# A change to a kernel

A Trainium2 kernel in raw Bass. Each change is traced through the code before it is run; then its result is given, and at the end why.

## The inputs

From the reference program:

~~~python
kernel_name = 'mk_macaron_d1_jaxref_r8_4761d8'
_drawn_inputs = setup_inputs
def setup_inputs(seed: int=0):
    np.random.seed(seed)
    _w = jnp.asarray
    def _L0_attn_setup():
        import jax, jax.numpy as jnp
        import numpy as np
        B, S, D = (2, 256, 256)
        H = 16
        HD = D // H
        key = jax.random.key(seed)
        ks = jax.random.split(key, 6)
        s = 1.0 / np.sqrt(D)
        return {'inputs': jax.random.normal(ks[0], (B, S, D), dtype=jnp.float32), 'w_q': jax.random.normal(ks[1], (D, D), dtype=jnp.float32) * s, 'w_k': jax.random.normal(ks[2], (D, D), dtype=jnp.float32) * s, 'w_v': jax.random.normal(ks[3], (D, D), dtype=jnp.float32) * s, 'w_o': jax.random.normal(ks[4], (D, D), dtype=jnp.float32) * s, 'b_o': jax.random.normal(ks[5], (D,), dtype=jnp.float32) * 0.02}
    _L0_attn_in = _L0_attn_setup()
    def _L0_ffn_setup():
        import jax, jax.numpy as jnp
        import numpy as np
        NUM_EXPERTS = 8
        TOP_K = 2
        key = jax.random.key(seed)
        ks = jax.random.split(key, 5)
        B, L, D, H = (2, 256, 256, 512)
        return {'layer_input': jax.random.normal(ks[0], (B, L, D), jnp.float32), 'router_weight': jax.random.normal(ks[1], (NUM_EXPERTS, D), jnp.float32) * 0.02, 'w_in': jax.random.normal(ks[2], (NUM_EXPERTS, 2 * H, D), jnp.float32) * 0.02, 'w_out': jax.random.normal(ks[3], (NUM_EXPERTS, D, H), jnp.float32) * 0.02, 'bias': jax.random.normal(ks[4], (D,), jnp.float32) * 0.02}
    _L0_ffn_in = _L0_ffn_setup()
    _d = {'L0_attn_inputs': _L0_attn_in['inputs'], 'L0_attn_w_q': _L0_attn_in['w_q'], 'L0_attn_w_k': _L0_attn_in['w_k'], 'L0_attn_w_v': _L0_attn_in['w_v'], 'L0_attn_w_o': _L0_attn_in['w_o'], 'L0_attn_b_o': _L0_attn_in['b_o'], 'L0_ffn_router_weight': _L0_ffn_in['router_weight'], 'L0_ffn_w_in': _L0_ffn_in['w_in'], 'L0_ffn_w_out': _L0_ffn_in['w_out'], 'L0_ffn_bias': _L0_ffn_in['bias']}
    _x0 = _d['L0_attn_inputs']
    _d['L0_attn_inputs'] = jax.random.normal(jax.random.fold_in(jax.random.key(seed), 1), (4, 256, 256), dtype=_x0.dtype)
    del _x0
    return _d
def setup_inputs(seed=0):
    import zlib
    import numpy as np
    out = dict(_drawn_inputs(seed))
    spreads = {}
    factors = {'L0_attn_b_o': 2.732,
     'L0_ffn_router_weight': 3.912,
     'L0_ffn_w_in': 3.387,
     'L0_ffn_w_out': 3.394}
    for name, (base, spread) in spreads.items():
        noise = np.random.default_rng([zlib.crc32(name.encode()), seed]).standard_normal(out[name].shape)
        drawn = base * np.exp(spread * noise) if base else spread * noise
        out[name] = jnp.asarray(drawn.astype(out[name].dtype))
    for name, factor in factors.items():
        out[name] = (out[name] * factor).astype(out[name].dtype)
    return out
~~~

## The kernel

This version passes the check below. Parts that the changes do not touch are left out, as marked.

~~~python
from contextlib import ExitStack
import numpy as np
import concourse.bass as bass
from concourse import mybir
ALU = mybir.AluOpType
ACT = mybir.ActivationFunctionType
F32 = mybir.dt.float32
F16 = mybir.dt.float16
BF16 = mybir.dt.bfloat16
I32 = mybir.dt.int32
U32 = mybir.dt.uint32
F32R = mybir.dt.float32r
AX_X = mybir.AxisListType.X
P = 128
BATCH, SEQ, D = 4, 256, 256
T = BATCH * SEQ
TILES = T // P
DK = D // P
E, TOPK, H = 8, 2, 512
HK = H // P
HEADS, HD = 16, 16
HPC = P // HD
HPAIRS = HEADS // 2
CPAIRS = HPC // 2
SLAG = 2
BLOCKS = (TOPK * T + E * (P - 1)) // P
EVEN, ODD = (BLOCKS + 1) // 2, BLOCKS // 2
LAST = 2
SCATTERED = BLOCKS - LAST
S_EVEN, S_ODD = (SCATTERED + 1) // 2, SCATTERED // 2
ACC_BANK = (5, 7, 3, 2)
PE_ROWS = (((1, 1), (2, 1), (3, 1), (3, 0)), ((1, 1), (2, 1), (3, 1)))
DVE_ROWS = tuple(tuple((i, k) for i in range(T // P // 2) for k in range(TOPK) if (i, k) not in rows) for rows in PE_ROWS)
PAIRS = TOPK * TILES
NEG = -1.0e30
AHEAD = 4
TURN_AFTER = 5
FULL = TOPK * T // P
PEELED = 3
LOOPED = (BLOCKS - 2 - PEELED) // 2
AFTER = PEELED + 2 * LOOPED
STAGES = 3
CONSTS = 20
IDENT_CONSTS = 3
KSLOTS = 2
P_SCALE = 2.0 ** 15
VBANK = (3, 4, 5, 6, 5, 6, 5, 6)
VALUES = {1: (0, 4), 3: (4, 6), 4: (6, 8)}
THIRDS = {3: (0, 4), 4: (4, 6), 5: (6, 8)}
VSLOTS = 4
LBANK = (3, 2)
CHUNK_STEP = (0, 3)
SUM_STEP, OUT_STEP = 5, 6
POOL_LEAD = 1
WARM_START, WARM_RANKS, WARM_PLAN, WARM_GATED = 12, (0, 6), (8, 6), (0, 0)
TPAIRS = TILES // 2
EPS = 1e-5
def build(nc, x_in, wq_in, wk_in, wv_in, wo_in, bo_in, wr_in, win_in, wout_in, bias_in, out):
    with ExitStack() as ctx:
        def sb(name, shape, dt=F32):
            return ctx.enter_context(nc.sbuf_tensor(name, shape, dt))
        def sem(name):
            return ctx.enter_context(nc.semaphore(name))
        bank = [ctx.enter_context(nc.psum_tensor(f"bank{i}", [P, 512], F32)) for i in range(8)]
        gate_dram = nc.dram_tensor("gate_scratch", (TOPK * T, 1), F32, kind="Internal").ap()
        xn_dram = nc.dram_tensor("xn_scratch", (T, D), F32, kind="Internal").ap()
        y_dram = nc.dram_tensor("y_scratch", (TOPK * T + BLOCKS * P, D), F32, kind="Internal").ap()
        w_hi = sb("w_hi", [P, E, DK, 2 * H], F32R)
        w_lo = sb("w_lo", [P, E, DK, 2 * H], F32R)
        with ExitStack() as room:
            slot_hot = [room.enter_context(nc.sbuf_tensor(f"slot_hot{k}", [P, TILES, P], F32R)) for k in range(LAST)]
        with ExitStack() as room:
            def room_sb(name, shape, dt=F32):
                return room.enter_context(nc.sbuf_tensor(name, shape, dt))
            wq, wk, wv, wo = [room_sb(name, [P, DK, D]) for name in ("wq", "wk", "wv", "wo")]
            v = room_sb("v", [P, TILES, HEADS, 3 * HD], BF16)
            v_rest = [room_sb(f"v_rest{u}", [P, HEADS, HD]) for u in range(VSLOTS)]
            with ExitStack() as inner_room:
                k_head = [inner_room.enter_context(nc.sbuf_tensor(f"k_head{u}", [P, 2, 2, SEQ], F32R)) for u in range(KSLOTS)]
            xnT_late = room_sb("xnT_late", [P, DK, T])
        w_out = sb("w_out", [P, E, HK, D])
        ctxT = wv
        xT_hi = [sb(f"xT_hi{u}", [P, DK, P], F32R) for u in range(2)]
        xT_lo = [sb(f"xT_lo{u}", [P, DK, P], F32R) for u in range(2)]
        q_hi, q_lo = xT_hi, xT_lo
        with ExitStack() as room:
            pT_hi = [room_sb(f"pT_hi{u}", [P, 3, P], F16) for u in range(4)]
            pT_lo = [room_sb(f"pT_lo{u}", [P, 3, P], F16) for u in range(4)]
            ctxv = room_sb("ctxv", [P, 2, HEADS, HD])
            room_sb("xnT_place", [P, DK, T])
            probs = [room_sb(f"probs{u}", [P, 2, 3, P]) for u in range(2)]
            k_hi = room_sb("k_hi", [P, DK, SEQ], F32R)
            k_lo = room_sb("k_lo", [P, DK, SEQ], F32R)
        with ExitStack() as room:
            room_sb("block_place", [P, 2 * 2 * D + 2 * H])
            gT_hi = room_sb("gT_hi", [P, HK, P], F32R)
            gT_lo = room_sb("gT_lo", [P, HK, P], F32R)
            wo_hi = [room_sb(f"wo_hi{u}", [P, HK, D], F32R) for u in range(2)]
            wo_lo = room_sb("wo_lo", [P, HK, D], F32R)
            gated_last = [room_sb(f"gated_last{part}", [P, D], F32R) for part in range(2)]
        with ExitStack() as room:
            gated_before = [room_sb("gated_before0", [P, D], F32R), room_sb("y_place", [P, D]),
# ... lines 103 to 140 left out
        before = sb("before", [P, P], F16)
        ones = sb("ones", [P, P], F16)
        col = sb("col", [P, P])
        block_edge = sb("block_edge", [P, E])
# ... lines 145 to 189 left out
        row_sum = placed[:, :, :, :].rearrange("p k i e -> p (k i e)")\
            .rearrange("p (b q h) -> p b q h", b=BATCH, q=2)
        inv_sum = sb("inv_sum", [P, 2, HEADS])
        x_loaded = [sem(f"x_loaded{i}") for i in range(TPAIRS)]
# ... lines 194 to 271 left out
        pv_done = sem("pv_done")
        inv_ready = sem("inv_ready")
        ctx_summed = sem("ctx_summed")
# ... lines 275 to 277 left out
        o_done = sem("o_done")
        attn_added = sem("attn_added")
        stats_done = sem("stats_done")
        block = ctx.enter_context(nc.Block())
        def after_first(f, j, n):
            return f or not isinstance(j, int) or j >= n
        def y_bank(j):
            return 1 if isinstance(j, int) and j == BLOCKS - 1 else 6
        def reach(eng, signal, count):
            if not isinstance(count, int) or count > 0:
                eng.wait_ge(signal, count)
        def sweep(eng, step):
            step(0, False, True)
            with eng.Fori(1, BATCH) as b:
                step(b, True, True)
            step(BATCH, True, False)
        def divide(eng, b):
            eng.wait_ge(inv_ready, b)
            eng.wait_ge(ctx_summed, b * 2)
            for qt in range(2):
                ins = eng.tensor_tensor(ctxv[:, qt, :, :], ctxv[:, qt, :, :],
                                        bc(inv_sum[:, qt, :], 2, [P, HEADS, HD]), ALU.mult)
            ins.then_inc(ctx_ready, 1)
        def bc(ap, axis, shape):
            return ap.unsqueeze(axis).to_broadcast(shape)
        x_rows = x_in.rearrange("b (j p) d -> p (b j) d", p=P)
# ... lines 304 to 313 left out
            def load_w_out(e):
                sp.dma_start(w_out[:, e, :, :], wout_in[e].rearrange("(k p) n -> p k n", p=P)).then_inc(wout_loaded[e], 16)
            def pass_on_w_out(f, experts=range(E)):
                for e in experts:
                    sp.wait_ge(wout_loaded[e], 16 * (f + 1))
                    sp.sem_inc(wout_ready)
            def split(e):
                sp.wait_ge(w_hi_ready, e + 1)
                sp.wait_ge(w_lo_front, e + 1)
                sp.wait_ge(w_lo_back, e + 1)
# ... lines 324 to 369 left out
        def _(pool):
            steps = [0]
            def then(ins):
                steps[0] += 1
                ins.then_inc(const_step, 1)
                pool.wait_ge(const_step, steps[0])
            def iota(t, pattern, base, mult):
                then(pool.iota(t, pattern, base=base, channel_multiplier=mult, allow_small_or_imprecise_dtypes=True))
            def select(t, pattern, base, mult, op, fill):
                then(pool.affine_select(out=t, in_=t, pattern=pattern, compare_op=op, fill=fill, base=base,
                                        channel_multiplier=mult))
            def inverse_root(phase, first=0, pairs=1):
                pool.wait_ge(var_ready, TPAIRS * phase + first + pairs)
                some = slice(2 * first, 2 * (first + pairs))
                pool.tensor_tensor(rstd[:, some], var_eps[:, some], minus_half[:, some], ALU.pow).then_inc(rstd_ready, pairs)
            then(pool.memset(ones[:, :], 1.0))
            then(pool.memset(ident[:, :], 0.0))
            select(ident[:, :], [[-1, P]], 0, 1, ALU.not_equal, 1.0)
# ... lines 388 to 410 left out
            def split_back(e):
                pool.wait_ge(w_hi_ready, e + 1)
                pool.tensor_tensor(w_lo[:, e, 1, :], stage[e % STAGES][:, 1, :], w_hi[:, e, 1, :].bitcast(F32),
                                   ALU.subtract).then_inc(w_lo_back, 1)
            def add_bias(phase, b):
                pool.wait_ge(xn_ready, TILES * (phase + 1))
                pool.tensor_tensor(x[:, :, :], x[:, :, :], bc(b[:, :], 1, [P, TILES, D]), ALU.add)\
                    .then_inc(bias_added, 1)
            def gather(f, j):
# ... lines 420 to 449 left out
            def ffn(f):
                if f == 0:
                    for e in range(TURN_AFTER):
                        split_back(e)
                pool.wait_ge(plan_ready, f + 1)
                pool.wait_ge(xn_stored, 16 * (f + 1))
                if f:
                    for i in range(TPAIRS):
                        pool.wait_ge(y_loaded[i], 16 * TOPK)
                for j in range(AHEAD):
                    if f == 0 and j == 2:
                        split_back(TURN_AFTER)
                    elif f == 0 and j == 3:
                        for e in range(TURN_AFTER + 1, E):
                            split_back(e)
                    gather(f, j)
                zero_rows(f)
                for j in range(SCATTERED):
                    if j + AHEAD < BLOCKS:
                        gather(f, j + AHEAD)
                    scatter(f, j)
                    if j == 6:
                        if f == 0:
                            pool.wait_ge(bias_loaded, 32)
                            then(pool.tensor_scalar(bias_half[:, :], bias_half[:, :], 0.5, None, ALU.mult))
                        add_bias(2 * f, bias_half)
                    elif j == SCATTERED // 2:
                        gather_gates(f)
                    elif j == SCATTERED // 2 + 2:
                        pool.wait_ge(gates_gathered, 16 * LAST * (f + 1))
                        pool.tensor_tensor(slot_gate[:, :], slot_gate[:, :], live[:, :], ALU.mult).then_inc(slot_gate_ready, 1)
                    half = j - (SCATTERED - 2 * LAST)
                    if half >= 0:
                        mark_tokens(f, half // 2, half % 2)
# ... lines 484 to 501 left out
            def step(b, old, new):
                for s in range(HPAIRS):
                    if old if s < SLAG else new:
                        mask_keys(b, s)
                    if old and new and s == SUM_STEP + POOL_LEAD:
                        divide(pool, b)
                    if s in THIRDS and not old:
                        for t in range(*THIRDS[s]):
                            pool.wait_ge(v_second_ready, t + 1)
                            pool.tensor_tensor(v[:, t, :, 2 * HD:3 * HD], v_rest[t % VSLOTS][:, :, :], v[:, t, :, HD:2 * HD],
                                               ALU.subtract).then_inc(v_ready, 1)
# ... lines 513 to 517 left out
        def _(act):
            def turn_out(phase, pairs=range(TPAIRS)):
                to = xnT_late if phase == 2 else xnT
                for pair in pairs:
                    act.wait_ge(xnT_in_psum, 4 * phase + pair + 1)
                    act.activation(to[:, :, pair * 256:(pair + 1) * 256],
                                   bank[pair % 2][:, :].rearrange("p (k t) -> p k t", k=DK), ACT.Copy)\
                        .then_inc(xnT_ready, 1)
            def scale_rows(f):
                for i, k in PE_ROWS[f]:
                    act.wait_ge(y_loaded[i], 16 * TOPK * (f + 1))
                    for t in (2 * i, 2 * i + 1):
                        ins = act.activation(y_in[:, t, k, :], y_in[:, t, k, :], ACT.Copy, scale=gate[:, k, t:t + 1])
                    ins.then_inc(y_scaled, 1)
            def split_front(e):
                act.wait_ge(stage_loaded[e % STAGES], 16 * (e // STAGES + 1))
                act.activation(w_hi[:, e, :, :], stage[e % STAGES][:, :, :], ACT.Copy).then_inc(w_hi_ready, 1)
# ... lines 535 to 558 left out
            def copy_y(f, j, u, scatters_before):
                act.wait_ge(y_done, f * BLOCKS + j + 1)
                if not isinstance(scatters_before, int) or scatters_before:
                    act.wait_ge(scattered[u], scatters_before * 16)
                if isinstance(j, int) and j == 1:
                    act.wait_ge(rows_zeroed, 16 * LAST * (f + 1))
                act.activation(y[u][:, :], bank[6][:, 0:D], ACT.Copy).then_inc(y_copied, 1)
            def gate_y(f, j):
                act.wait_ge(y_done, f * BLOCKS + j + 1)
                act.wait_ge(slot_gate_ready, f + 1)
                k = j - SCATTERED
                act.activation(gated_rows[k][0][:, :], bank[y_bank(j)][:, 0:D], ACT.Copy, scale=slot_gate[:, k:k + 1])\
                    .then_inc(gated_hi_ready, 1)
            def ffn(f):
                if f == 0:
                    turn_out(0, range(TPAIRS - 1))
                    split_front(0)
                act.wait_ge(xn_ready, TILES * (2 * f + 1))
                act.dma_start(xn_rows, (xn_late if f else xn)[:, :, :]).then_inc(xn_stored, 16)
                turn_out(2 * f, (TPAIRS - 1,))
                if f == 0:
                    for e in range(1, STAGES):
                        split_front(e)
                act.wait_ge(gap_ready, f + 1)
                act.activation(e1[:, :], gap[:, :], ACT.Exp).then_inc(e1_ready, 1)
                act.activation(unread[:, :], gap[:, :], ACT.Silu)
                base = (S_EVEN * f, S_ODD * f)
                if f == 0:
                    for e in range(STAGES, TURN_AFTER + 1):
                        split_front(e)
                copy_xT(f, 0, 0)
                if f == 0:
                    for e in range(TURN_AFTER + 1, E):
                        split_front(e)
                silu(f, 0, 0)
                copy_xT(f, 1, 1)
                act.wait_ge(plan_ready, f + 1)
                split_out(f, 0, 0)
                def body(j, u, of_parity, silu_next=True, copy_next=True):
                    if silu_next:
                        silu(f, j + 1, 1 - u)
                    copy_gT(f, j)
                    if silu_next:
                        split_out(f, j + 1, 1 - u)
                    if copy_next:
                        copy_xT(f, j + 2, u)
                    if isinstance(j, int) and j >= SCATTERED:
                        gate_y(f, j)
                    else:
                        copy_y(f, j, u, of_parity + base[u])
                for j in range(PEELED):
                    body(j, j % 2, j // 2)
                with act.Fori(0, LOOPED) as i:
                    for u in range(2):
                        body(i * 2 + (PEELED + u), (PEELED + u) % 2, i + (PEELED + u) // 2)
                for j in range(AFTER, BLOCKS):
                    body(j, j % 2, j // 2, j + 1 < BLOCKS, j + 2 < BLOCKS)
            ffn(0)
            scale_rows(0)
            act.activation(e1[:, :], gap[:, :], ACT.Exp)
            turn_out(1)
            act.wait_ge(x_added, TILES)
            def chunk(b, c):
                act.wait_ge(qk_done, b * DK + (c + 1))
                reach(act, head_scored, b * HPAIRS + (CPAIRS * (c + 1) - HPAIRS))
                act.activation(k_hi[:, c, :], bank[7][:, SEQ:2 * SEQ], ACT.Copy).then_inc(k_hi_ready, 1)
                act.activation(q_hi[c][:, :, :], bank[7][:, 0:SEQ].rearrange("p (q t) -> p q t", q=2), ACT.Copy,
                               scale=1.0 / SEQ ** 0.5).then_inc(qk_hi_ready, 1)
            def exps(b, s, tail):
                g = b * HPAIRS + (s - SLAG)
                p, u = (s - SLAG) % HPAIRS, s % 2
                batch = b if s >= SLAG else b - 1
                if tail:
                    act.wait_ge(tail_max_done, g + 1)
                    reach(act, probsT_done, g * 2 - 2)
                    for hh in range(2):
                        h = 2 * p + hh
                        act.activation(probs[u][:, hh, 1:3, :],
                                       bank[u][:, hh * SEQ:(hh + 1) * SEQ].rearrange("p (k t) -> p k t", k=2), ACT.Exp,
                                       bias=neg_max[u][:, 1, hh:hh + 1],
                                       accum_out=row_sum[:, bass.ds(batch, 1), 1, h:h + 1]).then_inc(tail_probs_ready, 1)
                    return
                act.wait_ge(head_max_done, g + 1)
                for hh in range(2):
                    h = 2 * p + hh
                    act.activation(probs[u][:, hh, 0, :], bank[2][:, P * hh:P * (hh + 1)], ACT.Exp,
                                   bias=neg_max[u][:, 0, hh:hh + 1],
                                   accum_out=row_sum[:, bass.ds(batch, 1), 0, h:h + 1]).then_inc(head_probs_ready, 1)
            def high(b, s):
                g = b * HPAIRS + (s - SLAG - 1)
                for hh in range(2):
                    act.wait_ge(probsT_done, g * 2 + (hh + 1))
                    reach(act, pv_done, g * 2 + (hh - 3))
                    act.activation(pT_hi[(s - 1) % 2 * 2 + hh][:, :, :],
                                   bank[3 + hh][:, 0:3 * P].rearrange("p (k t) -> p k t", k=3),
                                   ACT.Copy, scale=P_SCALE).then_inc(pT_hi_ready, 1)
            def step(b, old, new):
                for s in range(HPAIRS):
                    if not new and s == SUM_STEP:
                        turn_out(2, range(TPAIRS - 2))
                    if old and s == OUT_STEP:
                        act.wait_ge(ctxT_done, b)
                        act.activation(ctxT[:, :, :], bank[7][:, :].rearrange("p (k t) -> p k t", k=DK), ACT.Copy,
                                       scale=1.0 / P_SCALE).then_inc(ctxT_ready, 1)
                        if not new:
                            turn_out(2, (TPAIRS - 2,))
                    if old if s < SLAG else new:
                        exps(b, s, True)
                    if new and s in CHUNK_STEP:
                        chunk(b, CHUNK_STEP.index(s))
                    if old if s < SLAG else new:
                        exps(b, s, False)
                    if s in VALUES and not old:
                        first, last = VALUES[s]
                        for t in range(first, last + 1):
                            if t < last:
                                act.wait_ge(v_done, t + 1)
                                act.activation(v[:, t, :, 0:HD],
                                               bank[VBANK[t]][:, 0:D].rearrange("p (h d) -> p h d", h=HEADS),
                                               ACT.Copy).then_inc(v_first_ready, 1)
                            if t > first:
                                act.wait_ge(v_rest_ready, t)
                                act.activation(v[:, t - 1, :, HD:2 * HD], v_rest[(t - 1) % VSLOTS][:, :, :], ACT.Copy)\
                                    .then_inc(v_second_ready, 1)
                    if old if s < SLAG + 1 else new:
                        high(b, s)
            sweep(act, step)
            ffn(1)
            scale_rows(1)
        @block.vector
        def _(dve):
            steps = [0]
            def mark(ins):
                steps[0] += 1
                ins.then_inc(route_step, 1)
                return steps[0]
            def then(ins):
                dve.wait_ge(route_step, mark(ins))
            def measure(phase, i):
                two = slice(2 * i, 2 * i + 2)
                if phase == 0:
                    dve.wait_ge(x_loaded[i], 16)
                dve.bn_stats(stats[:, 2 * i, :], x[:, 2 * i, :])
                then(dve.bn_stats(stats[:, 2 * i + 1, :], x[:, 2 * i + 1, :]))
                dve.bn_aggr(mv[:, 2 * i, :], stats[:, 2 * i, :])
                then(dve.bn_aggr(mv[:, 2 * i + 1, :], stats[:, 2 * i + 1, :]))
                dve.tensor_scalar(var_eps[:, two], mv[:, two, 1], EPS, None, ALU.add).then_inc(var_ready, 1)
            def scale(phase, i):
                to = xn_late if phase == 2 else xn
                dve.wait_ge(rstd_ready, TPAIRS * phase + i + 1)
                for t in (2 * i, 2 * i + 1):
                    dve.tensor_scalar(to[:, t, :], x[:, t, :], mv[:, t, 0:1], rstd[:, t:t + 1], ALU.subtract, ALU.mult)\
                        .then_inc(xn_ready, 1)
            def normalise(phase):
                for i in range(TPAIRS + 1):
                    if i < TPAIRS:
                        measure(phase, i)
                    if i >= 1:
                        scale(phase, i - 1)
            def split_low(e):
                dve.wait_ge(w_hi_ready, e + 1)
                dve.tensor_tensor(w_lo[:, e, 0, :], stage[e % STAGES][:, 0, :], w_hi[:, e, 0, :].bitcast(F32),
                                  ALU.subtract).then_inc(w_lo_front, 1)
            def route(f):
# ... lines 723 to 747 left out
                dve.wait_ge(ranks_done, f + 1)
                placed_at = mark(dve.tensor_tensor(placed[:, :, :, :], choice[:, :, :, :], bc(ranks, 1, both), ALU.mult))
                over_at = mark(dve.tensor_tensor(over_edge[:, :, :], bc(bank[6][:, 0:E], 2, [P, E, E]),
                                                 bc(block_edge[:, :], 1, [P, E, E]), ALU.is_gt))
                dve.wait_ge(route_step, placed_at)
                rank_at = mark(dve.tensor_reduce(rank[:, :].rearrange("p (k i) -> p k i", k=TOPK), placed[:, :, :, :],
# ... lines 754 to 759 left out
                over_at = mark(dve.tensor_tensor(over_edge[:, :, :], expert_before[:, :, :],
                                                 bc(n_blocks[:, :], 1, [P, E, E]), ALU.mult))
                dve.wait_ge(route_step, rank_at)
                dve.tensor_scalar(blk_i[:, :], rank_i[:, :], P.bit_length() - 1, None, ALU.logical_shift_right)
# ... lines 764 to 766 left out
                def one_hot_rows(q):
                    shape = [P, q.stop - q.start, P]
                    return mark(dve.tensor_tensor(row_hot[:, q, :], bc(row_i[:, q], 2, shape), bc(col[:, :], 1, shape),
                                                  ALU.is_equal))
                dve.wait_ge(route_step, row_at)
# ... lines 772 to 786 left out
                dve.wait_ge(route_step, end_at)
                past_at = mark(dve.tensor_tensor(past[:, :, :], bc(end_block[:, :], 1, [P, BLOCKS, E]),
                                                 bc(block_no[:, :], 2, [P, BLOCKS, E]), ALU.is_le))
                dve.wait_ge(route_step, block_at)
                then(dve.tensor_tensor(blk_hot[:, :, :], bc(block_of[:, :], 2, [P, PAIRS, BLOCKS]),
                                       bc(block_no[:, :], 1, [P, PAIRS, BLOCKS]), ALU.is_equal))
                dve.tensor_tensor(blk_pair[:, :, :], blk_hot[:, :, :], bc(pair_id[:, :], 2, [P, PAIRS, BLOCKS]), ALU.mult)\
                    .then_inc(hot_ready, 1)
                dve.wait_ge(route_step, past_at)
# ... lines 796 to 815 left out
                each = [P, LAST, TILES]
                then(dve.tensor_tensor(slot_token[:, :, :], bc(gather_row[:, SCATTERED:BLOCKS], 2, each),
                                       bc(tile_edge[:, :], 1, each), ALU.subtract))
                dve.tensor_tensor(gate_row[:, :], gate_p[:, :], gate_q[:, :], ALU.bitwise_or).then_inc(slots_ready, 1)
            def copy_xT_low(f, j, u):
# ... lines 821 to 825 left out
            def expert(j):
                return dve.value_load(block_expert[0:1, bass.ds(j, 1)], min_val=0, max_val=E - 1)
# ... lines 828 to 833 left out
            def copy_gT_low(f, j):
                dve.wait_ge(gT_hi_ready, f * BLOCKS + j + 1)
                dve.tensor_tensor(gT_lo[:, :, :], bank[4][:, :].rearrange("p (c t) -> p c t", c=HK),
                                  gT_hi[:, :, :].bitcast(F32), ALU.subtract).then_inc(gT_lo_ready, 1)
# ... lines 838 to 864 left out
            def settle_all(f):
                settle(f, 0)
                for i in range(TPAIRS):
# ... lines 868 to 876 left out
                    if f == 0:
# ... lines 878 to 881 left out
                        if i >= 1:
                            scale(1, i - 1)
                        dve.wait_ge(route_step, measured)
                        dve.tensor_scalar(var_eps[:, two], mv[:, two, 1], EPS, None, ALU.add).then_inc(var_ready, 1)
                if f == 0:
                    scale(1, TPAIRS - 1)
            def ffn(f):
                route(f)
                if f == 0:
                    split_low(TURN_AFTER)
                copy_xT_low(f, 0, 0)
                if f == 0:
                    for e in range(TURN_AFTER + 1, E):
                        split_low(e)
                copy_xT_low(f, 1, 1)
                first = expert(0)
                gated(f, 0, 0)
                split_out_low(f, 0, 0, first)
                def body(j, u, gate_next=True, copy_next=True):
                    if gate_next:
                        e = expert(j + 1)
                    copy_gT_low(f, j)
                    if copy_next:
                        copy_xT_low(f, j + 2, u)
                    if gate_next:
                        gated(f, j + 1, 1 - u)
                        split_out_low(f, j + 1, 1 - u, e)
                for j in range(PEELED):
                    body(j, j % 2)
                with dve.Fori(0, LOOPED) as i:
                    for u in range(2):
                        body(i * 2 + (PEELED + u), (PEELED + u) % 2)
                for j in range(AFTER, BLOCKS):
                    body(j, j % 2, j + 1 < BLOCKS, j + 2 < BLOCKS)
                gate_y_low(f, SCATTERED)
                dve.wait_ge(bias_added, 2 * f + 1)
                add_rows(f, 0, 0)
                gate_y_low(f, SCATTERED + 1)
                add_rows(f, 0, 1)
                add_rows(f, 1, 0)
                settle_all(f)
# ... lines 923 to 925 left out
            def chunk(b, c):
                dve.wait_ge(qk_hi_ready, b * DK + (c + 1))
                dve.tensor_tensor(k_lo[:, c, :], bank[7][:, SEQ:2 * SEQ], k_hi[:, c, :].bitcast(F32), ALU.subtract)\
                    .then_inc(k_lo_ready, 1)
                dve.scalar_tensor_tensor(q_lo[c][:, :, :], bank[7][:, 0:SEQ].rearrange("p (q t) -> p q t", q=2),
                                         1.0 / SEQ ** 0.5, q_hi[c][:, :, :].bitcast(F32),
                                         ALU.mult, ALU.subtract).then_inc(qk_ready, 1)
            def maxima(b, s, tail):
                g = b * HPAIRS + (s - SLAG)
                u = s % 2
                if tail:
                    dve.wait_ge(tail_scored, g + 1)
                    reach(dve, tail_probs_ready, g * 2 - 2)
                    dve.tensor_reduce(neg_max[u][:, 1, :], bank[u][:, :].rearrange("p (h k) -> p h k", h=2),
                                      AX_X, ALU.max, negate=True).then_inc(tail_max_done, 1)
                else:
                    dve.wait_ge(head_scored, g + 1)
                    dve.tensor_reduce(neg_max[u][:, 0, :], bank[2][:, 0:2 * P].rearrange("p (h k) -> p h k", h=2),
                                      AX_X, ALU.max, negate=True).then_inc(head_max_done, 1)
            def low(b, s):
                g = b * HPAIRS + (s - SLAG - 2)
                for hh in range(2):
                    u = s % 2 * 2 + hh
                    dve.wait_ge(pT_hi_ready, g * 2 + (hh + 1))
                    dve.scalar_tensor_tensor(pT_lo[u][:, :, :], bank[3 + hh][:, 0:3 * P].rearrange("p (k t) -> p k t", k=3),
                                             P_SCALE, pT_hi[u][:, :, :], ALU.mult, ALU.subtract).then_inc(pT_lo_ready, 1)
            def add_up(b):
                sums = row_sum[:, bass.ds(b - 1, 1), :, :].rearrange("p o q h -> p (o q) h")
                dve.wait_ge(pv_done, b * HEADS)
                for qt in range(2):
                    dve.tensor_reduce(ctxv[:, qt, :, :], bank[5 + qt][:, :].rearrange("p (h w d) -> p h d w", w=2, d=HD),
                                      AX_X, ALU.add).then_inc(ctx_summed, 1)
                dve.reciprocal(inv_sum[:, :, :], sums).then_inc(inv_ready, 1)
            def add_attention(b):
                dve.wait_ge(o_done, b)
                rows = x[:, bass.ds(b * 2 - 2, 2), :]
                dve.tensor_tensor(rows, rows, bank[7][:, :].rearrange("p (q d) -> p q d", q=2), ALU.add)\
                    .then_inc(attn_added, 1)
            def measure_batch(b):
                dve.wait_ge(attn_added, b + 2)
                for t in (2 * b, 2 * b + 1):
                    ins = dve.bn_stats(stats[:, t, :], x[:, t, :])
                ins.then_inc(stats_done, 1)
            def sum_up(first, pairs):
                dve.wait_ge(stats_done, first + pairs)
                tiles = slice(2 * first, 2 * (first + pairs))
                for t in range(2 * first, 2 * (first + pairs)):
                    ins = dve.bn_aggr(mv[:, t, :], stats[:, t, :])
                then(ins)
                dve.tensor_scalar(var_eps[:, tiles], mv[:, tiles, 1], EPS, None, ALU.add).then_inc(var_ready, pairs)
            def step(b, old, new):
                for s in range(HPAIRS):
                    if old and s == SUM_STEP:
                        add_up(b)
                    if old if s < SLAG else new:
                        maxima(b, s, True)
                    if s in CHUNK_STEP and (old if s < SLAG + 2 else new):
                        low(b, s)
                    if old if s < SLAG else new:
                        maxima(b, s, False)
                    if new and s in CHUNK_STEP:
                        chunk(b, CHUNK_STEP.index(s))
                    if not new and s == 0:
                        measure_batch(0)
                    if not new and s == 1:
                        measure_batch(1)
                        measure_batch(2)
                        sum_up(0, TPAIRS - 1)
                    if not new and s == SUM_STEP:
                        divide(dve, b)
                        scale(2, 2)
                    if s not in CHUNK_STEP and (old if s < SLAG + 2 else new):
                        low(b, s)
                    if not new and s in (2, 3):
                        scale(2, s - 2)
                    if s in VALUES and not old:
                        for t in range(*VALUES[s]):
                            dve.wait_ge(v_first_ready, t + 1)
                            reach(dve, v_ready, t + 1 - VSLOTS)
                            dve.tensor_tensor(v_rest[t % VSLOTS][:, :, :],
                                              bank[VBANK[t]][:, 0:D].rearrange("p (h d) -> p h d", h=HEADS),
                                              v[:, t, :, 0:HD], ALU.subtract).then_inc(v_rest_ready, 1)
                    if s == OUT_STEP + 1:
                        if old:
                            add_attention(b)
                        else:
                            dve.sem_inc(attn_added, 1)
            sweep(dve, step)
            measure_batch(BATCH - 1)
            sum_up(TPAIRS - 1, 1)
            scale(2, TPAIRS - 1)
            ffn(1)
        @block.tensor
        def _(pe):
            def warm(n):
                for _ in range(n):
                    pe.matmul(bank[5][:, :], ones[:, :], bc(ones[:, :], 1, [P, 512 // P, P]), start=True, stop=True)
            def turn(phase, pairs=range(TPAIRS)):
                source = xn_late if phase == 2 else xn
                for pair in pairs:
                    pe.wait_ge(xn_ready, TILES * phase + 2 * pair + 2)
                    if pair >= 2:
                        pe.wait_ge(xnT_ready, 4 * phase + pair - 1)
                    for k in range(DK):
                        for i in range(2):
                            at = k * 256 + i * P
                            last = pe.transpose(bank[pair % 2][:, at:at + P], source[:, 2 * pair + i, k * P:(k + 1) * P],
                                                ident[:, :])
                    last.then_inc(xnT_in_psum, 1)
            def score_experts(f, pairs):
                source = xnT_late if f else xnT
                for pair in pairs:
                    pe.wait_ge(xnT_ready, 8 * f + pair + 1)
                    for i in (2 * pair, 2 * pair + 1):
                        for k in range(DK):
                            last = pe.matmul(bank[LBANK[pair == TPAIRS - 1]][:, i * E:(i + 1) * E], source[:, k, i * P:(i + 1) * P], wr[:, k, :],
                                             start=(k == 0), stop=(k == DK - 1))
                    if pair >= TPAIRS - 2:
                        last.then_inc(logits_done, 1)
            def route(f):
                pe.wait_ge(chosen_ready, f + 1)
                pe.wait_ge(const_step, CONSTS)
                flat = chosen[:, :, :].rearrange("p i e -> p (i e)")
                pe.matmul(bank[4][:, 0:TILES * E], before[:, :], flat, start=True, stop=False, skip_group_check=True)
                for i in range(TILES - 1):
                    left = TILES - 1 - i
                    pe.matmul(bank[4][:, (i + 1) * E:TILES * E].rearrange("p (i e) -> p i e", e=E), ones[:, :],
                              bc(chosen[:, i, :], 1, [P, left, E]), start=False, stop=(left == 1), skip_group_check=True)
                for i in range(TILES):
                    last = pe.matmul(bank[6][:, 0:E], ones[:, :], chosen[:, i, :], start=(i == 0), stop=(i == TILES - 1))
                last.then_inc(ranks_done, 1)
                warm(WARM_RANKS[f])
                pe.wait_ge(hot_ready, f + 1)
                for q in range(PAIRS):
                    last = pe.matmul(bank[7][:, 0:BLOCKS], row_hot[:, q, :], blk_pair[:, q, :], start=(q == 0),
                                     stop=(q == PAIRS - 1))
                last.then_inc(pairs_done, 1)
            def turn_block(f, j, u, gathers):
                pe.wait_ge(gathered[u], gathers * 16)
                if after_first(f, j, 1):
                    pe.wait_ge(xT_lo_ready, f * BLOCKS + j)
                for k in range(DK):
                    last = pe.transpose(bank[5][:, k * P:(k + 1) * P], xb[u][:, k * P:(k + 1) * P], ident[:, :])
                last.then_inc(xT_in_psum, 1)
            def expert(j):
                return pe.value_load(block_expert[0:1, bass.ds(j, 1)], min_val=0, max_val=E - 1)
# ... lines 1072 to 1096 left out
            def combine(f, j, u):
                pe.wait_ge(gT_hi_ready, f * BLOCKS + j + 1)
                if not isinstance(j, int) or 0 < j <= SCATTERED:
                    pe.wait_ge(y_copied, f * SCATTERED + j)
                for part, (tok, wts, ready) in enumerate(((gT_hi, wo_hi[u], wo_hi_ready), (gT_hi, wo_lo, wo_lo_ready),
# ... lines 1102 to 1107 left out
            def spread(f, j):
# ... lines 1109 to 1112 left out
                for i in range(TPAIRS):
                    for t in (2 * i, 2 * i + 1):
                        for part, rows in enumerate(gated_rows[k]):
                            last = pe.matmul(acc(t), slot_hot[k][:, t, :], rows[:, :], start=(k == 0 and part == 0 and t % 2 == 0),
                                             stop=(last_of[i] and part == 1 and t % 2 == 1), skip_group_check=True)
                    if last_of[i]:
                        last.then_inc(spread_done, 1)
            def acc(t):
                return bank[ACC_BANK[t // 2]][:, t % 2 * D:(t % 2 + 1) * D]
            def add_scaled(f):
                for n, (i, k) in enumerate(PE_ROWS[f]):
                    pe.wait_ge(y_scaled, f * len(PE_ROWS[0]) + n + 1)
                    last_of = all(pair != i for pair, _ in PE_ROWS[f][n + 1:])
                    for t in (2 * i, 2 * i + 1):
                        last = pe.matmul(acc(t), ident[:, :], y_in[:, t, k, :], start=False, stop=(last_of and t % 2 == 1),
                                         skip_group_check=True)
                    if last_of:
                        last.then_inc(spread_done, 1)
            def ffn(f):
                if f == 0:
                    for pair in range(TPAIRS):
                        turn(0, (pair,))
                        if pair == 0:
                            pe.wait_ge(router_loaded, 16)
                        else:
                            score_experts(0, (pair - 1,))
                else:
                    turn(2, (TPAIRS - 1,))
                score_experts(f, (TPAIRS - 1,))
                route(f)
                pe.wait_ge(plan_ready, f + 1)
                warm(WARM_PLAN[f])
                base = (EVEN * f, ODD * f)
                turn_block(f, 0, 0, base[0] + 1)
                first = expert(0)
                project(f, 0, 0, 0, first)
                project(f, 0, 0, 1, first)
                second = expert(1)
                turn_block(f, 1, 1, base[1] + 1)
                project(f, 1, 1, 0, second)
                warm(WARM_GATED[f])
                turn_gated(f, 0, 0)
                project(f, 1, 1, 1, second)
                def body(j, u, of_parity, gated_next=True, block_next=True):
                    if block_next:
                        e = expert(j + 2)
                        turn_block(f, j + 2, u, of_parity + (base[u] + 2))
                    combine(f, j, u)
                    if block_next:
                        project(f, j + 2, u, 0, e)
                    if gated_next:
                        turn_gated(f, j + 1, 1 - u)
                    if block_next:
                        project(f, j + 2, u, 1, e)
                for j in range(PEELED):
                    body(j, j % 2, j // 2)
                with pe.Fori(0, LOOPED) as i:
                    for u in range(2):
                        body(i * 2 + (PEELED + u), (PEELED + u) % 2, i + (PEELED + u) // 2)
                for j in range(AFTER, BLOCKS):
                    body(j, j % 2, j // 2, j + 1 < BLOCKS, j + 2 < BLOCKS)
                for j in range(SCATTERED, BLOCKS):
                    spread(f, j)
                add_scaled(f)
            pe.wait_ge(const_step, IDENT_CONSTS)
            warm(WARM_START)
            ffn(0)
            turn(1)
            pe.wait_ge(attn_w_loaded, 64)
            pe.wait_ge(xnT_ready, 8)
            def chunk(b, c):
                if c:
                    pe.wait_ge(qk_ready, b * DK + c)
                else:
                    reach(pe, attn_added, b)
                for w, to in ((wq, 0), (wk, SEQ)):
                    for k in range(DK):
                        last = pe.matmul(bank[7][:, to:to + SEQ], w[:, k, c * P:(c + 1) * P], xnT[:, k, bass.ds(b * SEQ, SEQ)],
                                         start=(k == 0), stop=(k == DK - 1))
                last.then_inc(qk_done, 1)
# ... lines 1193 to 1199 left out
            def scores(b, s, tail):
                g = b * HPAIRS + (s - SLAG)
                c, u = (s - SLAG) % HPAIRS // CPAIRS, s % 2
                keys = k_head[s % KSLOTS]
                mask = bc(neg_mask[:, :], 1, [P, 2, P])
                if tail:
                    if (s - SLAG) % CPAIRS == 0:
                        pe.wait_ge(qk_ready, b * DK + (c + 1 - (DK if s < SLAG else 0)))
                    pe.wait_ge(k_head_ready, g + 1)
                    reach(pe, tail_probs_ready, g * 2 - 2)
                    to = bank[u][:, :].rearrange("p (h k) -> p h k", h=2)
                else:
                    reach(pe, head_probs_ready, g * 2)
                    to = bank[2][:, 0:2 * P].rearrange("p (h k) -> p h k", h=2)
                width = SEQ if tail else P
                for n, (q, part) in enumerate(((q_hi[c], 0), (q_hi[c], 1), (q_lo[c], 0))):
                    pe.matmul(to, q[:, 1 if tail else 0, :], keys[:, part, :, 0:width], start=(n == 0), stop=False)
                pe.matmul(to[:, :, width - P:width], ident_b[:, :], mask, start=False, stop=True)\
                    .then_inc(tail_scored if tail else head_scored, 1)
            def turn_probs(b, s):
                g = b * HPAIRS + (s - SLAG - 2)
                for hh in range(2):
                    pe.wait_ge(head_probs_ready, g * 2 + (hh + 1))
                    reach(pe, pT_lo_ready, g * 2 + (hh - 1))
                    for i in range(3):
                        last = pe.transpose(bank[3 + hh][:, i * P:(i + 1) * P], probs[s % 2][:, hh, i, :], ident[:, :])
                    last.then_inc(probsT_done, 1)
            def weigh(b, s):
                g = b * HPAIRS + (s - SLAG - 3)
                ago = s < SLAG + 3
                for hh in range(2):
                    h = 2 * ((s - SLAG - 3) % HPAIRS) + hh
                    u = (s - 1) % 2 * 2 + hh
                    pe.wait_ge(pT_lo_ready, g * 2 + (hh + 1))
                    both, second = slice(2 * HD * h, 2 * HD * (h + 1)), slice(2 * HD * h + HD, 2 * HD * (h + 1))
                    for i, (qt, kt) in enumerate(((0, 0), (1, 0), (1, 1))):
                        rows = v[:, bass.ds(b * 2 + (kt - 2 * ago), 1), h, :]
                        to = bank[5 + qt]
                        pe.matmul(to[:, both], pT_hi[u][:, i, :], rows[:, :, 0:2 * HD], start=(kt == 0), stop=False)
                        pe.matmul(to[:, second], pT_hi[u][:, i, :], rows[:, :, 2 * HD:3 * HD], start=False, stop=False)
                        last = pe.matmul(to[:, both], pT_lo[u][:, i, :], rows[:, :, 0:2 * HD], start=False, stop=(kt == qt))
                    last.then_inc(pv_done, 1)
            def turn_context(b, new):
                pe.wait_ge(ctx_ready, b)
                if new:
                    pe.wait_ge(qk_ready, b * DK + DK)
                for c in range(DK):
                    for qt in range(2):
                        heads = ctxv[:, qt, c * HPC:(c + 1) * HPC, :].rearrange("p h d -> p (h d)")
                        last = pe.transpose(bank[7][:, c * SEQ + qt * P:c * SEQ + (qt + 1) * P], heads, ident[:, :])
                last.then_inc(ctxT_done, 1)
            def project_out(b):
                pe.wait_ge(ctxT_ready, b)
                for qt in range(2):
                    for c in range(DK):
                        last = pe.matmul(bank[7][:, qt * D:(qt + 1) * D], ctxT[:, c, qt * P:(qt + 1) * P], wo[:, c, :],
                                         start=(c == 0), stop=(c == DK - 1))
                last.then_inc(o_done, 1)
            def step(b, old, new):
                for s in range(HPAIRS):
                    if old and s == OUT_STEP + 1:
                        project_out(b)
                        if not new:
                            score_experts(1, range(TPAIRS - 1))
                    if old if s < SLAG else new:
                        scores(b, s, True)
                    if old if s < SLAG + 2 else new:
                        if not old and s == SLAG + 2:
                            pe.wait_ge(v_rest_ready, VALUES[1][1])
                        turn_probs(b, s)
                    if not new and s == SUM_STEP:
                        turn(2, range(TPAIRS - 2))
                    if old and s == OUT_STEP:
                        turn_context(b, new)
                        if not new:
                            turn(2, (TPAIRS - 2,))
                    if new and s in CHUNK_STEP:
                        chunk(b, CHUNK_STEP.index(s))
                    if old if s < SLAG else new:
                        scores(b, s, False)
                    if old if s < SLAG + 3 else new:
                        if s == SLAG + 3:
                            if old:
                                pe.wait_ge(ctx_summed, b * 2)
                            else:
                                pe.wait_ge(v_rest_ready, TILES)
                                pe.wait_ge(v_ready, 2)
                        weigh(b, s)
                    if s in VALUES and not old:
                        values(*VALUES[s])
                if not old:
                    pe.wait_ge(v_ready, TILES)
            sweep(pe, step)
            ffn(1)
def kernel(**inputs):
    import concourse.bacc as bacc
    from concourse.bass_utils import run_bass_kernel_spmd
    def lay(name, turned=False):
        a = np.asarray(inputs[name])
        return np.ascontiguousarray(np.swapaxes(a, -1, -2) if turned else a)
    arrays = {
        "x": lay("L0_attn_inputs"),
        "wq_t": lay("L0_attn_w_q", True),
        "wk_t": lay("L0_attn_w_k", True),
        "wv_t": lay("L0_attn_w_v", True),
        "wo_t": lay("L0_attn_w_o", True),
        "bo": lay("L0_attn_b_o"),
        "wr_t": lay("L0_ffn_router_weight", True),
        "win_t": lay("L0_ffn_w_in", True),
        "wout_t": lay("L0_ffn_w_out", True),
        "bias": lay("L0_ffn_bias"),
    }
    nc = bacc.Bacc("TRN2", target_bir_lowering=False, num_devices=1)
    ins = [nc.dram_tensor(f"in_{n}", a.shape, F32, kind="ExternalInput").ap() for n, a in arrays.items()]
    out = nc.dram_tensor("out", (BATCH, SEQ, D), F32, kind="ExternalOutput").ap()
    build(nc, *ins, out)
    return run_bass_kernel_spmd(nc, [{f"in_{n}": a for n, a in arrays.items()}], core_ids=[0]).results[0]["out"]
~~~

## The check

Each version is built for the chip and then run in the instruction-level simulator with its race detector on. The run must end, and the outputs must be finite and agree with the reference within bounds. A version can fail by a data race, a semaphore race, a deadlock, NaN or inf, wrong values, a read of memory that it has not written, or a refusal by the build. The simulator fills memory that was never written with NaN and refuses most reads of bytes that still belong to an earlier tile. The race detector takes semaphore waits and drains, with what follows from them, as order. Queue order serves between TensorE's matmuls and transposes, except in the row-tile case below; on another engine it does not order a compute instruction's write after an earlier compute instruction's read, whatever the distance. It also counts as data races, when nothing orders them, two engines on one PSUM bank and 32-partition quadrant, reads included; two matmuls from different row tiles of one tiling mode into one bank and quadrant; and two Pool instructions in which different Q7 cores both read or both write the same 16 partitions, the cores being counted from each operand's start partition. A wait on an engine's compute instruction covers its earlier compute instructions. Most reads of SBUF or PSUM bytes last written under another tensor's name are refused, padding included.

## Change 1, to the kernel above

~~~diff
--- before.py
+++ after.py
@@ -53,6 +53,7 @@
 SUM_STEP, OUT_STEP = 5, 6
 POOL_LEAD = 1
 WARM_START, WARM_RANKS, WARM_PLAN, WARM_GATED = 12, (0, 6), (8, 6), (0, 0)
+WARM_END = 2
 TPAIRS = TILES // 2
 EPS = 1e-5
 def build(nc, x_in, wq_in, wk_in, wv_in, wo_in, bo_in, wr_in, win_in, wout_in, bias_in, out):
@@ -655,13 +656,13 @@
             def step(b, old, new):
                 for s in range(HPAIRS):
                     if not new and s == SUM_STEP:
-                        turn_out(2, range(TPAIRS - 2))
+                        turn_out(2, range(1))
                     if old and s == OUT_STEP:
                         act.wait_ge(ctxT_done, b)
                         act.activation(ctxT[:, :, :], bank[7][:, :].rearrange("p (k t) -> p k t", k=DK), ACT.Copy,
                                        scale=1.0 / P_SCALE).then_inc(ctxT_ready, 1)
                         if not new:
-                            turn_out(2, (TPAIRS - 2,))
+                            turn_out(2, range(1, TPAIRS - 1))
                     if old if s < SLAG else new:
                         exps(b, s, True)
                     if new and s in CHUNK_STEP:
@@ -985,19 +986,18 @@
                         maxima(b, s, False)
                     if new and s in CHUNK_STEP:
                         chunk(b, CHUNK_STEP.index(s))
-                    if not new and s == 0:
-                        measure_batch(0)
-                    if not new and s == 1:
-                        measure_batch(1)
-                        measure_batch(2)
-                        sum_up(0, TPAIRS - 1)
                     if not new and s == SUM_STEP:
                         divide(dve, b)
+                        scale(2, 1)
                         scale(2, 2)
                     if s not in CHUNK_STEP and (old if s < SLAG + 2 else new):
                         low(b, s)
-                    if not new and s in (2, 3):
-                        scale(2, s - 2)
+                    if not new and s < BATCH - 1:
+                        measure_batch(s)
+                        if s == BATCH - 2:
+                            sum_up(0, BATCH - 1)
+                    if not new and s == SUM_STEP - 1:
+                        scale(2, 0)
                     if s in VALUES and not old:
                         for t in range(*VALUES[s]):
                             dve.wait_ge(v_first_ready, t + 1)
@@ -1261,18 +1261,22 @@
                         project_out(b)
                         if not new:
                             score_experts(1, range(TPAIRS - 1))
+                            warm(WARM_END)
                     if old if s < SLAG else new:
                         scores(b, s, True)
                     if old if s < SLAG + 2 else new:
                         if not old and s == SLAG + 2:
                             pe.wait_ge(v_rest_ready, VALUES[1][1])
                         turn_probs(b, s)
+                        if not new and s >= SLAG:
+                            warm(WARM_END)
                     if not new and s == SUM_STEP:
-                        turn(2, range(TPAIRS - 2))
+                        turn(2, range(1))
+                        warm(WARM_END)
                     if old and s == OUT_STEP:
                         turn_context(b, new)
                         if not new:
-                            turn(2, (TPAIRS - 2,))
+                            turn(2, range(1, TPAIRS - 1))
                     if new and s in CHUNK_STEP:
                         chunk(b, CHUNK_STEP.index(s))
                     if old if s < SLAG else new:
~~~

### Trace

1. The hunks in order.
- `WARM_END = 2`: a new constant.
- ACT `step`, last sweep (b=4, `new` false): s=5 copies pair 0 only and s=6 copies pairs 1, 2. Touches banks 0/1, `xnT_late`, `xnT_in_psum`, `xnT_ready`.
- DVE `step`, last sweep: `measure_batch(s)` moves to the end of s=0,1,2, `sum_up(0, 3)` to s=2, `scale(2, 0)` to s=4, and `scale(2, 1)` to s=5 after `divide`, where `scale(2, 2)` already stands. Touches `stats`, `mv`, `var_eps`, `xn_late`, `stats_done`, `var_ready`, `rstd_ready`, `xn_ready`.
- PE `step`, last sweep: `warm(2)` is added after `score_experts` (s=7), after `turn_probs` (s=2,3) and after `turn` (s=5). `turn(2, ...)` is regrouped as pair 0, then pairs 1, 2. `warm` touches bank 5.

2. What `warm` writes: `pe.matmul(bank[5][:, :], ones[:, :], bc(ones...), start=True, stop=True)`. It has no wait and no increment. It covers all 512 columns and 128 partitions of bank 5, and every element becomes the sum of 128 products 1·1 = 128.0.

3. Who else uses bank 5 in the sweep? `weigh` has `to = bank[5 + qt]`, so query tile 0 accumulates there, head h at columns 32h..32h+31. The reader is `add_up`: `dve.tensor_reduce(ctxv[:, qt, :, :], bank[5 + qt][:, :]...)`, after `dve.wait_ge(pv_done, b * HEADS)`.

4. PE order in step b=4 (old true, new false). `weigh` runs for s<5, with pair (s−5)%8 = 3,4,5,6,7 at s=0..4, so heads 6..15 of batch 3. Pairs 0,1,2 (heads 0..5) were written at s=5,6,7 of step b=3. `turn_probs` runs for s<4, and the warm condition `not new and s >= SLAG` holds at s=2 and s=3.
- s=0: heads 6,7 go to columns 192..255.
- s=1: heads 8,9 go to columns 256..319.
- s=2: `turn_probs`, `warm(2)`, then heads 10,11 at columns 320..383.
- s=3: `turn_probs`, `warm(2)`, then heads 12,13 at columns 384..447.
- s=4: heads 14,15 at columns 448..511. The last increment takes `pv_done` to 64.

5. Do the warms at s=2,3 destroy live data? The Trainium skill, "PSUM — Partial Sum Buffer", states that matmuls start and complete in program order, and that a `first_mm` matmul overwrites the elements it names. The s=3 warm therefore leaves 128.0 in columns 0..383, where the results of heads 0..11 stood. Heads 12..15 begin with `start=(kt == 0)` true and are right. `add_up(4)` at s=5 reads the bank only after `pv_done` ≥ 64, so rows 0..127 of batch 3 get 128+128 = 256 for heads 0..11. After `inv_sum` and `1/P_SCALE` that is at most 256/32768 ≈ 0.008, finite but not the context. Wrong values are certain, but they are judged only when the run ends.

6. Do those two warms also race? The previous DVE read of bank 5 is `add_up(3)`. At b=3, s=5, PE executed `pe.wait_ge(ctx_summed, b * 2)` = 6, and everything later on PE follows it. The next read waits on `pv_done` ≥ 64, raised by a later matmul, and that wait covers the earlier ones. Both sides are ordered, so the s=2,3 warms corrupt silently.

7. The s=5 warm against `add_up(4)`. In earlier steps `pe.wait_ge(ctx_summed, b * 2)` guards bank 5, but it sits under `if old if s < SLAG + 3 else new`, which at s=5 evaluates `new`, false for b=4. It is not issued. PE at s=5 runs only `turn(2, range(1))` and then `warm`. The single wait is `pe.wait_ge(xn_ready, TILES * phase + 2 * pair + 2)` = 16+0+2 = 18. `xn_ready` stands at 16 after phases 0 and 1, and `scale(2, 0)` raises it to 17, 18 at the end of DVE s=4. `add_up(4)` is issued at the start of DVE s=5, after those increments, so waiting for 18 does not cover it.

8. Is there an order the other way, with the warm before the read? `add_up` waits only on `pv_done` ≥ 64, raised at s=4, before the warm in PE order. The warm carries no semaphore. So the TensorE write of bank 5, all four quadrants, and the VectorE read of bank 5 have no order in either direction. The detector counts two engines on one bank and quadrant as a race whatever the timing. The two are also close in time: the transposes start once `scale(2, 0)` ends, which is when DVE moves on to the reduce. The same skill page states that such a collision raises an error on the chip.

9. The s=7 warm. `turn_context` waited `ctx_ready` ≥ 4, raised by `divide(dve, 4)` after `eng.wait_ge(ctx_summed, b * 2)` = 8, so both reduces are complete. The next bank 5 user is `warm(WARM_RANKS[1])` on the same engine. This one is ordered.

10. Can a hang come earlier in the reordered DVE work?
- `measure_batch(s)` waits `attn_added` ≥ s+2 = 2,3,4. The count is 1 from the `sem_inc` at b=0 plus 3 from b=1..3, so 4 and all are met.
- `sum_up(0, 3)` waits `stats_done` ≥ 3, reached after `measure_batch(2)` on the line before, and raises `var_ready` from 8 to 11.
- `scale(2, 0)` waits `rstd_ready` ≥ 9, from Pool's `inverse_root`. Its call site is left out; as printed it waits on `var_ready`, and Pool has no `mask_keys` work after s=1 when `new` is false.
- DVE `low` at s=3 needs `pT_hi_ready`, which depends on `turn_probs`, which does not wait on `xn_ready`.

No cycle shows in the printed lines.

11. The turn regrouping.
- Pair 0 needs `xn_ready` 18 and writes bank 0; ACT waits `xnT_in_psum` 9.
- At s=6, pair 1 needs 20 and pair 2 needs 22, both raised at DVE s=5.
- Pair 2 reuses bank 0 and waits `xnT_ready` ≥ 8+2−1 = 9, raised by ACT's pair 0 copy at s=5.
- ACT then waits 10 and 11 after `ctxT_done` ≥ 4, which PE raises first.
- Earlier readers of banks 0/1 are the tail `exps` at s=0,1. `turn_probs` waits `head_probs_ready` up to 64, raised on ACT after the tail exps, which covers them, and the DVE tail maxima precede those through `tail_max_done`.

Counts and order hold here.

12. Operands: `warm` is an existing instruction with fp16 `ones` into one full fp32 bank of 512 columns. No new tile is allocated, and `ones` was written by Pool before `const_step` 3, which PE waited for at the start. The build has nothing to refuse.

13. Weighing. Two faults follow from the printed lines. The overwrite of heads 0..11 at s=2,3 happens first in execution but gives finite numbers that are compared only after the run. The s=5 warm and the `tensor_reduce` of `bank[5]` in `add_up(4)` are unordered on every schedule, and the detector meets this during the run. The forecast is a data race on PSUM bank 5, with wrong values behind it.

Verdict before the run: it fails with a data race (chance of passing: 2 in 100).

### Result

The version failed with a data race.

~~~text
PsumBankConflict: PSUM bank conflict (core 0): PE WRITE(bank5) and the earlier DVE READ(bank5) both use PSUM bank 5, partitions 0-31, and nothing orders them: the earlier instruction is DVE instruction #403 and engine PE is only synchronized with DVE instructions through #402.
Prior Instruction I-2767 : DVE TensorReduce wait:S[pv_done]>=64 out=[dt.float32@ctxv_set:[[512, 128], [1, 256]]] in=[dt.float32@bank5_set:[[512, 128], [32, 16], [1, 16], [16, 2]]] op=AluOpType.add axis=AxisListType.X  update:S[ctx_summed]++1
Current Instruction I-5201 :  PE Matmult out=[dt.float32@bank5_set:[[512, 128], [1, 512]]] in=[dt.float16@ones_set:[[128, 128], [0, 4], [1, 128]], dt.float16@ones_set:[[128, 128], [1, 128]]] start_tensor_calc=True stop_tensor_calc=True tile_size=(128, 128) tile_position=(0, 0) 
~~~

## Trying a fix

Steps 7 and 8 found this: I-5201 is the s=5 `warm` in bank 5, I-2767 (DVE #403) the reduce of `add_up(4)`; PE is synchronized through #402 only. Step 5's overwrite shares the cause. A repair must supply drained banks: 0 at s=2,3 and 1 at s=5.

~~~diff
--- before.py
+++ after.py
@@ -1018,7 +1018,7 @@
         @block.tensor
         def _(pe):
-            def warm(n):
+            def warm(n, to=5):
                 for _ in range(n):
-                    pe.matmul(bank[5][:, :], ones[:, :], bc(ones[:, :], 1, [P, 512 // P, P]), start=True, stop=True)
+                    pe.matmul(bank[to][:, :], ones[:, :], bc(ones[:, :], 1, [P, 512 // P, P]), start=True, stop=True)
             def turn(phase, pairs=range(TPAIRS)):
                 source = xn_late if phase == 2 else xn
@@ -1270,8 +1270,8 @@
                         turn_probs(b, s)
                         if not new and s >= SLAG:
-                            warm(WARM_END)
+                            warm(WARM_END, 0)
                     if not new and s == SUM_STEP:
                         turn(2, range(1))
-                        warm(WARM_END)
+                        warm(WARM_END, 1)
                     if old and s == OUT_STEP:
                         turn_context(b, new)
~~~

At s=2 `turn_probs` waits for `head_probs_ready` 62, behind the last ACT and DVE reads of bank 0; at s=3 it waits for 64, which frees bank 1. Pair 0 later overwrites all of bank 0 and pair 1 all of bank 1. The s=7 warm stays behind `ctx_ready` 4. No semaphore count changes. The remaining risk is the regrouped work around left-out lines, likely Pool's call of `inverse_root`. Chance of passing: 90 in 100.

The patched version passed the check.

The pass confirms the forecast: the three warms in banks 0 and 1 and the s=7 warm left in bank 5 raise no race, and the values agree. It cures the fault: the s=5 warm no longer writes the bank that `add_up(4)` reads, and nothing live is overwritten. The try's "must" is too strict about the banks: the s=5 warm could also have stayed in bank 5 behind a wait for `ctx_summed` ≥ 8. No wait is added and no warm or regrouping given up. The run tested the bank moves only together, so it does not single out the overwrite at s=2,3, and the patched version was not run on a chip.

## Why change 1 failed

The rule is the check's own: two engines on one PSUM bank and quadrant need an order. Before the change, PE wrote nothing to bank 5 between the last `weigh` and `ffn(1)`, which follows the `ctx_ready` wait of `turn_context`.

A chip is exposed as well: the Trainium skill, "PSUM — Partial Sum Buffer", says such an overlap raises `PSUM_COLLISION` and readers mostly get wrong data.

The trace in hindsight. Steps 7 and 8 decided it: no wait for `ctx_summed` ≥ 8 precedes the warm at b=4, s=5, and `xn_ready` 18 stops just short of `add_up(4)`.

Step 10 rested on the left-out call of `inverse_root`; the first run got past `scale(2, 0)`, and the patched version ran to its end with the same regrouping. The overwrite of heads 0..11 in step 5 follows from the code, but its wrong values were not run, since the race ended the check; the patched version moves those warms to bank 0.

To carry over. When a dummy warm-up matmul is inserted at a new point, check whether its PSUM bank holds live accumulations there and which wait orders it against that bank's reader on another engine. Evaluate the guarding conditions for the peeled last trip, where such a wait may not be issued.
